# A change to a kernel

A Trainium2 kernel in Tile. Each change is traced through the code before it is run; then its result is given, and at the end why.

## The reference

~~~python
import numpy as np
import jax
import jax.numpy as jnp
def _softmax(x, axis=-1):
    return jax.nn.softmax(x, axis=axis)
def _gelu(x):
    return jax.nn.gelu(x, approximate=True)
def _silu(x):
    return jax.nn.silu(x)
def _sigmoid(x):
    return jax.nn.sigmoid(x)
def _layernorm(x, axis=-1, eps=1e-05):
    m = jnp.mean(x, axis=axis, keepdims=True)
    v = jnp.var(x, axis=axis, keepdims=True)
    return (x - m) / jnp.sqrt(v + eps)
def _scatter_add(tgt, idx, src, axis=0):
    return tgt.at[idx].add(src)
def _segment_sum(src, seg, n):
    return jax.ops.segment_sum(src, seg, n)
kernel_name = 'mk_gnn_preln_d1_gnn_r8_4bba0d'
def setup_inputs(seed: int=0):
    np.random.seed(seed)
    _w = jnp.asarray
    def _rec_inputs():
        import jax
        import jax.numpy as jnp
        _gk = jax.random.key(seed)
        x = -0.000202 + 1 * jax.random.normal(jax.random.fold_in(_gk, 1), (12500, 128), jnp.float32)
        src = jax.random.randint(jax.random.fold_in(_gk, 2), (400000,), 0, 12500, jnp.int32)
        dst = jnp.minimum((12500 * jax.random.uniform(jax.random.fold_in(_gk, 3), (400000,)) ** 2.0).astype(jnp.int32), 99999)
        _o = jnp.argsort(dst, stable=True)
        src = src[_o]
        dst = dst[_o]
        edge_attr_20 = jax.random.uniform(jax.random.fold_in(_gk, 12), (400000, 20), jnp.float32, 0.0, 1)
        edge_weight = jax.random.uniform(jax.random.fold_in(_gk, 13), (400000,), jnp.float32, 0.0, 0.999998)
        return (x, src, dst, edge_attr_20, edge_weight)
    x, src, dst, edge_attr_20, edge_weight = _rec_inputs()
    def _L0_gnn_setup():
        import jax, jax.numpy as jnp
        import numpy as np
        from jax.scipy.special import erf
        N_NODES = 6250
        N_EDGES = 100000
        N_BASIS = 128
        N_RBF = 20
        N_FILT = 128
        def smu(x, alpha=0.01, mu=2.5):
            return ((1 + alpha) * x + (1 - alpha) * x * erf(mu * (1 - alpha) * x)) / 2
        key = jax.random.key(seed)
        ks = jax.random.split(key, 16)
        x = jax.random.normal(ks[0], (N_NODES, N_BASIS), dtype=jnp.float32)
        f_ij = jax.random.uniform(ks[1], (N_EDGES, N_RBF), dtype=jnp.float32)
        rcut_ij = jax.random.uniform(ks[2], (N_EDGES,), dtype=jnp.float32)
        idx_i = jnp.sort(jax.random.randint(ks[3], (N_EDGES,), 0, N_NODES))
        idx_j = jax.random.randint(ks[4], (N_EDGES,), 0, N_NODES)
        s = lambda n: 1.0 / np.sqrt(n)
        W_in2f = jax.random.normal(ks[5], (N_FILT, N_BASIS), dtype=jnp.float32) * s(N_BASIS)
        W_f1 = jax.random.normal(ks[6], (N_FILT, N_RBF), dtype=jnp.float32) * s(N_RBF)
        b_f1 = jnp.zeros((N_FILT,), jnp.float32)
        W_f2 = jax.random.normal(ks[7], (N_FILT, N_FILT), dtype=jnp.float32) * s(N_FILT)
        b_f2 = jnp.zeros((N_FILT,), jnp.float32)
        W_o1 = jax.random.normal(ks[8], (N_BASIS, N_FILT), dtype=jnp.float32) * s(N_FILT)
        b_o1 = jnp.zeros((N_BASIS,), jnp.float32)
        W_o2 = jax.random.normal(ks[9], (N_BASIS, N_BASIS), dtype=jnp.float32) * s(N_BASIS)
        b_o2 = jnp.zeros((N_BASIS,), jnp.float32)
        return dict(x=x, f_ij=f_ij, rcut_ij=rcut_ij, idx_i=idx_i, idx_j=idx_j, W_in2f=W_in2f, W_f1=W_f1, b_f1=b_f1, W_f2=W_f2, b_f2=b_f2, W_o1=W_o1, b_o1=b_o1, W_o2=W_o2, b_o2=b_o2)
    _L0_gnn_all = _L0_gnn_setup()
    _L0_gnn_in = {k: v for k, v in _L0_gnn_all.items() if k in ('W_in2f', 'W_f1', 'b_f1', 'W_f2', 'b_f2', 'W_o1', 'b_o1', 'W_o2', 'b_o2')}
    del _L0_gnn_all
    return {'x': x, 'src': src, 'dst': dst, 'edge_attr_20': edge_attr_20, 'edge_weight': edge_weight, 'L0_gnn_W_in2f': _L0_gnn_in['W_in2f'], 'L0_gnn_W_f1': _L0_gnn_in['W_f1'], 'L0_gnn_b_f1': _L0_gnn_in['b_f1'], 'L0_gnn_W_f2': _L0_gnn_in['W_f2'], 'L0_gnn_b_f2': _L0_gnn_in['b_f2'], 'L0_gnn_W_o1': _L0_gnn_in['W_o1'], 'L0_gnn_b_o1': _L0_gnn_in['b_o1'], 'L0_gnn_W_o2': _L0_gnn_in['W_o2'], 'L0_gnn_b_o2': _L0_gnn_in['b_o2']}
def reference(x, src, dst, edge_attr_20, edge_weight, L0_gnn_W_in2f, L0_gnn_W_f1, L0_gnn_b_f1, L0_gnn_W_f2, L0_gnn_b_f2, L0_gnn_W_o1, L0_gnn_b_o1, L0_gnn_W_o2, L0_gnn_b_o2):
    import jax
    import jax.numpy as jnp
    def _L0_gnn_ref(x, f_ij, rcut_ij, idx_i, idx_j, W_in2f, W_f1, b_f1, W_f2, b_f2, W_o1, b_o1, W_o2, b_o2):
        import jax, jax.numpy as jnp
        import numpy as np
        from jax.scipy.special import erf
        N_NODES = 6250
        N_EDGES = 100000
        N_BASIS = 128
        N_RBF = 20
        N_FILT = 128
        def smu(x, alpha=0.01, mu=2.5):
            return ((1 + alpha) * x + (1 - alpha) * x * erf(mu * (1 - alpha) * x)) / 2
        h = x @ W_in2f.T
        Wij = smu(f_ij @ W_f1.T + b_f1) @ W_f2.T + b_f2
        Wij = Wij * rcut_ij[:, None]
        x_ij = h[idx_j] * Wij
        agg = jax.ops.segment_sum(x_ij, idx_i, num_segments=h.shape[0])
        out = smu(agg @ W_o1.T + b_o1) @ W_o2.T + b_o2
        return out
    h = jnp.maximum(_layernorm(x, axis=-1), 0.0)
    x = x + _L0_gnn_ref(h, edge_attr_20, edge_weight, src, dst, L0_gnn_W_in2f, L0_gnn_W_f1, L0_gnn_b_f1, L0_gnn_W_f2, L0_gnn_b_f2, L0_gnn_W_o1, L0_gnn_b_o1, L0_gnn_W_o2, L0_gnn_b_o2)
    return x
_drawn_inputs = setup_inputs
def setup_inputs(seed=0):
    import zlib
    import numpy as np
    out = dict(_drawn_inputs(seed))
    spreads = {'L0_gnn_b_f1': (0.0, 0.1),
     'L0_gnn_b_f2': (0.0, 0.1),
     'L0_gnn_b_o1': (0.0, 0.1),
     'L0_gnn_b_o2': (0.0, 0.1)}
    factors = {}
    for name, (base, spread) in spreads.items():
        noise = np.random.default_rng([zlib.crc32(name.encode()), seed]).standard_normal(out[name].shape)
        drawn = base * np.exp(spread * noise) if base else spread * noise
        out[name] = jnp.asarray(drawn.astype(out[name].dtype))
    for name, factor in factors.items():
        out[name] = (out[name] * factor).astype(out[name].dtype)
    return out
~~~

## The kernel

This version passes the check below. Parts that the changes do not touch are left out, as marked.

~~~python
import math
from contextlib import ExitStack
import concourse.bass as bass
import concourse.tile as tile
from concourse import mybir
from concourse._compat import with_exitstack
from concourse.masks import make_identity
F32 = mybir.dt.float32
BF = mybir.dt.bfloat16
I32 = mybir.dt.int32
F16 = mybir.dt.float16
AF = mybir.ActivationFunctionType
# ... lines 13 to 15 left out
PSUM = bass.MemoryType.PSUM
P = 128
EPS = 1e-5
ALPHA, MU = 0.01, 2.5
ZS = MU * (1.0 - ALPHA) * math.sqrt(2.0)
GC = (1.0 - ALPHA) / ZS
LIN = ALPHA / GC
SUP = 8
GRP = 4
WIN = 128
PARTS = (59, 59, 59, 59, 48, 37, 27, 27, 16)
SIGMA = 5.8
ROW = P + 1
BIG = 32768.0
ZP = 128
# ... lines 31 to 52 left out
):
    nc = tc.nc
    N, D = x.shape
    R, E = f_t.shape
    NT = E // P
    assert D == P and E % P == 0
    NB = (N + P - 1) // P
# ... lines 60 to 62 left out
    def bin_rows(t, b, n):
        return t[b * P:(b + n) * P, :].rearrange("(b p) f -> p b f", p=P)
    sups = chunks(NT, SUP)
    NS = len(sups)
    eps_of, left = [], NS
# ... lines 68 to 74 left out
    EPOCHS = len(eps_of)
    CAP, ZMIN = [], []
# ... lines 77 to 81 left out
    Q = [c // P for c in CAP]
    ROWS = 2 * max(Q)
    SPAN = [ROWS // q for q in Q]
    assert all(NB * c < 1 << 24 and c < BIG for c in CAP)
    const = ctx.enter_context(tc.tile_pool(name="const", bufs=1))
    dram = ctx.enter_context(tc.tile_pool(name="dram", bufs=1, space=bass.MemoryType.DRAM))
    h_dram = dram.tile([N + WIN, 3 * D], BF, name="h_dram")
    rel_dram = dram.tile([1, E], BF, name="rel_dram")
    bufs = [dram.tile([NB * CAP[k], ROW], F32, name=f"buf{k}") for k in range(EPOCHS)]
# ... lines 91 to 93 left out
    ident = const.tile([P, P], F32, name="ident")
    make_identity(nc, ident)
    eps = const.tile([P, 1], F32, name="eps")
# ... lines 97 to 99 left out
    pcol = const.tile([P, 1], F32, name="pcol")
    nc.gpsimd.iota(pcol, pattern=[[0, 1]], base=0, channel_multiplier=1,
                   allow_small_or_imprecise_dtypes=True)
# ... lines 103 to 107 left out
    nc.vector.tensor_scalar(lift, ident, BIG, None, op0=ALU.mult)
    nc.vector.scalar_tensor_tensor(tri, irow, pcol, lift, op0=ALU.is_gt, op1=ALU.add)
# ... lines 110 to 115 left out
    CH = 4 * P
# ... lines 117 to 121 left out
    hi_b = const.tile([P, NT], BF, name="hi_b")
    lo_b = const.tile([P, NT], BF, name="lo_b")
    w_sb = const.tile([P, NT], F32, name="w_sb")
    base_i = const.tile([1, NS], I32, name="base_i")
    agg = const.tile([P, NB * P], F32, name="agg")
    w_in = const.tile([P, P], F32, name="w_in")
    w_f1 = const.tile([P, P], F32, name="w_f1")
    w_f2 = const.tile([P, P], F32, name="w_f2")
    b2 = const.tile([P, 1], F32, name="b2")
    b2row = const.tile([1, P], F32, name="b2row")
    b1 = const.tile([P, 1], F32, name="b1")
    bz = const.tile([P, 1], F32, name="bz")
    w_o1 = const.tile([P, P], F32, name="w_o1")
    w_o2 = const.tile([P, P], F32, name="w_o2")
    bo2 = const.tile([P, P], F32, name="bo2")
    CB = 2
    zero = const.tile([ZP, CB * max(c - z for c, z in zip(CAP, ZMIN)) * ROW // ZP], F32, name="zero")
    cleans = [(b, n) for b, n in chunks(NB - 1, CB)] + [(NB - 1, 1)]
    def clear(k, c, engine):
        b, n = cleans[c]
        if b == NB - 1:
            m = CAP[k] * ROW // ZP
            rows = bufs[k][b * CAP[k]:(b + 1) * CAP[k], :].rearrange("(p s) r -> p (s r)", p=ZP)
            for o, w in chunks(m, zero.shape[1]):
                engine.dma_start(rows[:, o:o + w], zero[:, :w])
            return None
        m = (CAP[k] - ZMIN[k]) * ROW // ZP
        rows = bufs[k][b * CAP[k]:(b + n) * CAP[k], :].rearrange("(b c) r -> b c r", c=CAP[k])[:, ZMIN[k]:, :]
        return engine.dma_start(rows.rearrange("b (p s) r -> p b (s r)", p=ZP),
                                zero[:, :n * m].rearrange("p (b m) -> p b m", b=n))
    HEAD = 4
    BY = 50
    x_sb = agg.rearrange("p (b d) -> p b d", d=D)
    mv = const.tile([P, NB, 2], F32, name="mv")
    rstd = const.tile([P, NB], F32, name="rstd")
    def stats(pool, b):
        st = pool.tile([P, 6], F32, name="st")
        nc.vector.bn_stats(st, x_sb[:, b, :])
        nc.vector.bn_aggr(mv[:, b, :], st)
    def deviations(a, b):
        nc.scalar.activation(rstd[:, a:b], mv[:, a:b, 1], AF.Sqrt, bias=eps)
        nc.vector.reciprocal(rstd[:, a:b], rstd[:, a:b])
    def rows_of_h(b, n, xn, xt, left, hs, psum):
        def normed():
            for j in range(n):
                nc.vector.tensor_scalar(xn[:, j], x_sb[:, b + j, :], mv[:, b + j, 0:1], rstd[:, b + j:b + j + 1],
                                        op0=ALU.subtract, op1=ALU.mult)
        def turned():
            pt = kept[0] = psum("pt")
            for j in range(n):
                nc.tensor.transpose(pt[:, j, :], xn[:, j], ident)
        def cut():
            nc.scalar.activation(xt[:, :n], kept[0][:, :n], AF.Relu)
        def product():
            ph = kept[0] = psum("ph")
            for j in range(n):
                nc.tensor.matmul(ph[:, j, :], xt[:, j, :], w_in, start=True, stop=True)
        def first_part():
            nc.scalar.activation(hs[:, :n, 0, :], kept[0][:, :n], AF.Copy)
            nc.vector.tensor_sub(left[:, :n], kept[0][:, :n], hs[:, :n, 0, :])
        def other_parts():
            nc.scalar.activation(hs[:, :n, 1, :], left[:, :n], AF.Copy)
            nc.vector.tensor_sub(hs[:, :n, 2, :], left[:, :n], hs[:, :n, 1, :])
            nc.sync.dma_start(h_dram[b * P:(b + n) * P, :].rearrange("(b p) d -> p b d", p=P),
                              hs[:, :n].rearrange("p n k d -> p n (k d)"))
        kept = [None]
        return [normed, turned, cut, product, first_part, other_parts]
    units = [(b, n, P) for b, n in chunks(NB - 1, GRP)] + [(NB - 1, 1, LASTB)]
# ... lines 190 to 192 left out
    def old_rows(unit, xr, queue):
        b, n, rows = unit
        if rows == P:
            queue.dma_start(xr[:, :n, :], bin_rows(x, b, n))
        else:
            queue.dma_start(xr[:rows, 0, :], x[b * P:N, :])
    def with_bias(unit, xr, engine):
        b, n, rows = unit
        engine.tensor_add(xr[:rows, :n], xr[:rows, :n], bo2[:rows].unsqueeze(1).to_broadcast([rows, n, P]))
    def half(unit, po, ge):
        w = width(unit)
        nc.tensor.matmul(po[:, :w], w_o1, agg[:, unit[0] * P:unit[0] * P + w], start=True, stop=True)
        nc.scalar.activation(ge[:, :w], po[:, :w], AF.Gelu, scale=ZS, bias=bz)
    def bent(unit, po, ge, sm):
        w = width(unit)
        nc.vector.scalar_tensor_tensor(sm[:, :w], po[:, :w], LIN, ge[:, :w], op0=ALU.mult, op1=ALU.add)
    def rest(unit, sm, py):
        b, n, rows = unit
        for j in range(n):
            nc.tensor.matmul(py[:rows, j, :], sm[:, j * P:j * P + rows], w_o2, start=True, stop=True)
    def stored(unit, py, xr, ys, queue):
        b, n, rows = unit
        nc.vector.tensor_add(ys[:rows, :n], py[:rows, :n], xr[:rows, :n, :])
        if rows == P:
            queue.dma_start(bin_rows(out, b, n), ys[:, :n])
        else:
            queue.dma_start(out[b * P:N, :], ys[:rows, 0])
    with tc.tile_pool(name="ld", bufs=4) as ld, \
            tc.tile_pool(name="edge", bufs=2) as edge, \
            tc.tile_pool(name="cnt", bufs=3) as cnt, \
            tc.tile_pool(name="msg", bufs=6) as msg, \
            tc.tile_pool(name="row", bufs=4) as rowp, \
            tc.tile_pool(name="ps2", bufs=2, space=PSUM) as ps2, \
            tc.tile_pool(name="ps1", bufs=1, space=PSUM) as ps1, \
            tc.manual_schedule(engines={ET.PE, ET.DVE, ET.Activation, ET.SP}):
        irow_ps = ps1.tile([P, GRP * P], F32, name="irow_ps")[:, 0:P]
# ... lines 229 to 236 stand in the diff
        def bank(name):
            return ps2.tile([P, GRP, P], F32, name="pg")
        def head_of(c):
            a, n = c * CH, min(CH, NT - c * CH)
# ... lines 241 to 250 stand in the diff
            def fetched():
                nc.sync.dma_start(di, dst_col[:, a:a + n])
                nc.sync.dma_start(si, src_col[:, a:a + n])
# ... lines 254 to 259 stand in the diff
                flat = pb.rearrange("p j e -> p (j e)")[:, :m * SUP].rearrange("p (s t) -> p s t", t=SUP)
                nc.tensor.matmul(flat, ones1, base_f[:, :m].unsqueeze(2).to_broadcast([1, m, SUP]),
                                 start=True, stop=True)
            def lowered():
                nc.vector.tensor_sub(rel, rel, kept[0].rearrange("p j e -> p (j e)")[:, :n])
            def turned():
                pd = kept[0] = bank("pd")
                for j, (o, w) in enumerate(cells):
                    nc.tensor.transpose(pd[:w, j, :], rel[:, o:o + w], ident)
            def written():
                w = cells[-1][1]
                whole = len(cells) - (w < P)
                if whole:
                    nc.scalar.activation(rb[:, :whole], kept[0][:, :whole], AF.Copy)
                    nc.sync.dma_start(rel_dram[0, a * P:(a + whole * P) * P].rearrange("(c t e) -> t c e", t=P, e=P),
                                      rb[:, :whole])
                if w < P:
                    nc.scalar.activation(rb[:w, whole], kept[0][:w, whole], AF.Copy)
                    nc.sync.dma_start(rel_dram[0, (a + whole * P) * P:(a + n) * P].rearrange("(t e) -> t e", e=P),
                                      rb[:w, whole])
            def limits():
                nc.vector.tensor_reduce(lh[:, 0, c:c + 1], rel, op=ALU.min, axis=AX.X)
                nc.vector.tensor_reduce(lh[:, 1, c:c + 1], rel, op=ALU.max, axis=AX.X)
            def bounded():
                most = edge.tile([1, 1], F32, name="most")
                nc.vector.tensor_reduce(most, base_f[:, :early], op=ALU.max, axis=AX.X)
# ... lines 286 to 326 stand in the diff
        epoch = [k for k, (a, n) in enumerate(eps_of) for _ in range(n)]
        first = {a * PER: k for k, (a, n) in enumerate(eps_of)}
        loaded, onehot, bins_of, slots, hidden, taken = {}, {}, {}, {}, {}, {}
        def load(s):
            if s >= NS:
                return
            t0, nt = sups[s]
            e0, n = t0 * P, nt * P
# ... lines 335 to 346 stand in the diff
            at = nc.sync.value_load(base_i[0:1, s:s + 1], min_val=0, max_val=N)
            nc.sync.dma_start(hw, h_dram[bass.ds(at, WIN), :])
            loaded[s] += (hw,)
        def pick(s):
            if s >= NS:
                return
            n = sups[s][1] * P
            oh = edge.tile([P, SUP * P], BF, name="oh", bufs=3)
            nc.vector.tensor_scalar(oh[:, :n], loaded[s][1][:, :n], pcol, None, op0=ALU.is_equal)
# ... lines 356 to 361 stand in the diff
            t, n = groups[g]
            po = cnt.tile([P, GRP, NB], F16, name="po")
            nc.vector.tensor_tensor(po[:, :n], irow_ps[:, :NB].unsqueeze(1).to_broadcast([P, n, NB]),
                                    hi_b[:, t:t + n].unsqueeze(2).to_broadcast([P, n, NB]), op=ALU.is_equal)
            co = cnt.tile([P, GRP + 1, NB], F16, name="co")
# ... lines 367 to 373 stand in the diff
                pl, cl, nl = last.pop(0)
                nc.vector.tensor_add(co[:, 0], cl[:, nl - 1], pl[:, nl - 1])
            more = g + 1 in first or g + 1 in (NG, BY)
            for j in range(1, n + more):
                nc.vector.tensor_add(co[:, j], co[:, j - 1], po[:, j - 1])
            last[0] = (po, co, n)
            bins_of[g] = (po, co)
        counts = {}
        def count(g):
            if g >= NG:
                return
            n = groups[g][1]
            po, co = bins_of.pop(g)
            pc = ps1.tile([P, GRP, P], F32, name="pc")[:, :, 0:NB]
            nc.tensor.matmul(pc[:, :n], ones_h, co[:, :n], start=True, stop=False)
            nc.tensor.matmul(pc[:, :n], tri, po[:, :n], start=False, stop=True)
            counts[g] = pc
            if g + 1 == BY:
                pt = ps1.tile([P, GRP * P], F32, name="ph")[:, :NB]
                nc.tensor.matmul(pt, ones_h, co[:, n], start=True, stop=True)
                mm = cnt.tile([P, 2], F32, name="mm")
                nc.vector.tensor_reduce(mm[:, 0:1], pt[:, :NB - 1], op=ALU.max, axis=AX.X)
                nc.vector.tensor_scalar(bad[:, 3:4], mm[:, 0:1], float(ZMIN[0]), None, op0=ALU.is_gt)
            if g + 1 in first or g + 1 == NG:
                k = epoch[g // PER]
                pt = ps1.tile([P, GRP, P], F32, name="ph")[:, 0, :NB]
# ... lines 400 to 402 left out
                nc.vector.tensor_reduce(mm[:, 1:2], pt[:, :NB - 1], op=ALU.min, axis=AX.X)
                i = 4 + 2 * k
                nc.vector.tensor_scalar(bad[:, i:i + 1], mm[:, 0:1], float(CAP[k]), None, op0=ALU.is_gt)
                nc.vector.tensor_scalar(bad[:, i + 1:i + 2], mm[:, 1:2], float(ZMIN[k]), None, op0=ALU.is_lt)
        def read(g):
            if g >= NG:
                return
            n = groups[g][1]
            sl = cnt.tile([P, GRP], F32, name="sl")
            pc = counts.pop(g)
            for j in range(n):
                jk = cnt.tile([P, NB], F32, name="jk")
                nc.scalar.activation(jk, pc[:, j], AF.Relu, bias=nbig, accum_out=sl[:, j:j + 1])
            slots[g] = sl
        def number(g):
            if g >= NG:
                return
            (t, n), k = groups[g], epoch[g // PER]
            t0, hic = begins[k]
            ix = cnt.tile([P, GRP], I32, name="ix", bufs=8)
            nc.vector.scalar_tensor_tensor(ix[:, :n], slots.pop(g)[:, :n], float(CAP[k] - 1), hic[:, t - t0:t - t0 + n],
# ... lines 424 to 426 left out
        def hide(g):
            if g >= NG or g // PER >= SOON:
                return
            n = groups[g][1] * P
            o = g % PER * GRP * P
            pu = ps1.tile([P, GRP * P], F32, name="pu")
            nc.tensor.matmul(pu[:, :n], w_f1, loaded[g // PER][0][:, o:o + n], start=True, stop=True)
            units_of[g] = pu
        def bend(g):
            if g >= NG or g // PER >= SOON:
                return
            n = groups[g][1] * P
            ge = edge.tile([P, GRP * P], F32, name="ge")
            nc.scalar.activation(ge[:, :n], units_of[g][:, :n], AF.Gelu, scale=ZS)
            hidden[g] = ge
        def smooth(g):
            if g >= NG or g // PER >= SOON:
                return
            n = groups[g][1] * P
            sm = edge.tile([P, GRP * P], F32, name="sm")
            nc.vector.scalar_tensor_tensor(sm[:, :n], units_of.pop(g)[:, :n], LIN, hidden[g][:, :n],
                                           op0=ALU.mult, op1=ALU.add)
            hidden[g] = sm
        rows_of = {}
        def gather(g):
            if g >= NG:
                return
            n = groups[g][1] * P
            o = g % PER * GRP * P
            oh, hw = onehot[g // PER], loaded[g // PER][2]
            ph = ps1.tile([P, GRP * P], F32, name="ph")
            for q in range(3):
                nc.tensor.matmul(ph[:, :n], hw[:, q * D:(q + 1) * D], oh[:, o:o + n], start=(q == 0), stop=(q == 2))
            rows_of[g] = ph
        def take(g):
            if g >= NG or g // PER >= SOON:
                return
            n = groups[g][1] * P
            hg = edge.tile([P, GRP * P], F32, name="hg")
            nc.scalar.activation(hg[:, :n], rows_of[g][:, :n], AF.Copy)
            rows_of[g] = hg
        pws = {}
        def weigh(g):
            if g >= NG or g // PER >= SOON:
                return
            n = groups[g][1] * P
            pw = ps1.tile([P, GRP * P], F32, name="pw")
            nc.tensor.matmul(pw[:, :n], w_f2, hidden.pop(g)[:, :n], start=True, stop=True)
            pws[g] = pw
# ... lines 476 to 481 left out
        def ahead_load(g):
            s = g // PER
            t0, nt = sups[s]
# ... lines 485 to 501 left out
        def ahead_weigh(g):
            n = groups[g][1] * P
            pw = ps1.tile([P, GRP * P], F32, name="pw")
            nc.tensor.matmul(pw[:, :n], w_f2, hidden.pop(g)[:, :n], start=True, stop=True)
            pws[g] = pw
        def ahead_keep(g):
            n = groups[g][1] * P
            o = g % PER * GRP * P
            wx = edge.tile([P, GRP * P], F32, name="ge")
            nc.scalar.activation(wx[:, :n], pws.pop(g)[:, :n], AF.Copy)
            nc.sync.dma_start(filters[g // PER - SOON][:, o:o + n], wx[:, :n])
        mixed = {}
        def mix(g):
            if g >= NG:
                return
            n = groups[g][1] * P
            mt = edge.tile([P, GRP * P], F32, name="mt")
            if g // PER >= SOON:
                o = g % PER * GRP * P
                pws[g] = loaded[g // PER][0][:, o:o + n]
            nc.vector.scalar_tensor_tensor(mt[:, :n], pws.pop(g)[:, :n], b2, rows_of.pop(g)[:, :n],
                                           op0=ALU.add, op1=ALU.mult)
            mixed[g] = mt
        def turn(g):
            n = groups[g][1]
            pt = ps1.tile([P, GRP, P], F32, name="pt")
            mt = mixed.pop(g)
            for j in range(n):
                nc.tensor.transpose(pt[:, j, :], mt[:, j * P:(j + 1) * P], ident)
            mixed[g] = pt
        def send(g):
            t, n = groups[g]
            ms = msg.tile([P, GRP, ROW], F32, name="ms")
            nc.vector.tensor_copy(ms[:, :n, P], lo_b[:, t:t + n])
            pt = mixed.pop(g)
            for j in range(n):
                nc.scalar.activation(ms[:, j, 0:P], pt[:, j], AF.Copy, scale=w_sb[:, t + j:t + j + 1])
            k, ix = epoch[g // PER], taken.pop(g)
            for j in range(n):
                i = nc.gpsimd.indirect_dma_start(
                    out=bufs[k][:, :], out_offset=bass.IndirectOffsetOnAxis(ap=ix[:, j:j + 1], axis=0),
# ... lines 543 to 551 left out
        for k in range(EPOCHS):
            cs = list(range(-(-NB // SPAN[k])))
# ... lines 554 to 557 left out
        def fetch(k, c):
# ... lines 559 to 561 left out
            n = min(SPAN[k], NB - b)
            rw = rowp.tile([P, ROWS, ROW], F32, name="rw")
            nc.sync.dma_start(rw[:, :n * Q[k]].rearrange("p (b q) r -> p b (q r)", b=n),
                              bufs[k][b * CAP[k]:(b + n) * CAP[k], :].rearrange("(b p q) r -> p b (q r)", b=n, p=P))
            rows_in[c] = rw
        def choose(k, c):
# ... lines 568 to 570 left out
            m = min(SPAN[k], NB - b) * Q[k]
            se = rowp.tile([P, ROWS, P], F32, name="se", bufs=2)
            nc.vector.tensor_tensor(se[:, :m], irow_ps.unsqueeze(1).to_broadcast([P, m, P]),
                                    rows_in[c][:, :m, P:P + 1].to_broadcast([P, m, P]), op=ALU.is_equal)
            sel[c] = se
        def add(k, b, q):
# ... lines 577 to 584 left out
                             stop=(q == Q[k] - 1))
            if q < Q[k] - 1:
                return
            if i == SPAN[k] - 1 or b == NB - 1:
                rows_in.pop(c), sel.pop(c)
                fetch(k, behind(k, c, AHEAD))
            if g == GRP - 1 or b == NB - 1:
                dst = agg[:, (b - g) * P:(b + 1) * P]
                src = pgs[0][:, :g + 1].rearrange("p b n -> p (b n)")
                if k == 0:
                    nc.vector.tensor_copy(dst, src)
                else:
                    nc.vector.tensor_add(dst, dst, src)
        AHEAD = 4
        def begin(k):
            for c in order_of[k][:AHEAD]:
                fetch(k, c)
        def parts(k, upto):
            nonlocal done
            while done < upto:
# ... lines 605 to 654 stand in the diff
            nc.vector.tensor_scalar(w_o2, w_o2, GC, None, op0=ALU.mult)
            nc.vector.tensor_scalar(bz, b1, ZS, None, op0=ALU.mult)
            nc.vector.tensor_scalar(b1w, onesb, b1, LIN, op0=ALU.mult, op1=ALU.mult)
            pb1 = bank("pb1")[:, 0, :]
            nc.tensor.matmul(pb1, b1w, w_o2, start=True, stop=True)
            nc.vector.tensor_add(bo2, bo2, pb1)
        def named(make, names):
            box = {}
            def run(name, begin):
                if begin:
                    box.update(make())
                box[name]()
            return [lambda name=name, i=i: run(name, i == 0) for i, name in enumerate(names)]
        def old_piece(a, n):
            for b, m in chunks(n, n if a + n < NB else n - 1):
                if a + b < NB - 1:
                    nc.sync.dma_start(x_sb[:, a + b:a + b + m, :], bin_rows(x, a + b, m))
                else:
                    nc.sync.dma_start(x_sb[:LASTB, NB - 1, :], x[(NB - 1) * P:N, :])
        def rows_unit(b, n):
            rw = rowp.tile([P, ROWS, ROW], F32, name="rw")
            four = [rw[:, j * GRP:(j + 1) * GRP, 0:P] for j in range(3)]
            return dict(enumerate(rows_of_h(b, n, *four, parts_tile(), bank)))
# ... lines 678 to 684 stand in the diff
            if loads:
                steps.append(loads.pop(0))
            for f in mine:
# ... lines 688 to 694 stand in the diff
        units_of_rows = [named(lambda b=b, n=n: rows_unit(HEAD + b, n), range(6)) for b, n in chunks(NB - HEAD, GRP)]
        for i in range(0, len(units_of_rows), 2):
            for pair in zip(*units_of_rows[i:i + 2]):
                steps += pair
        steps.append(output_bias)
        steps.append(lambda: nc.vector.memset(fx, 1.0))
        steps.append(lambda: ahead_load(ahead[0]))
        COUNT = len(steps)
# ... lines 703 to 710 stand in the diff
            s = g // PER
# ... lines 712 to 717 stand in the diff
                cleared = 0
            if g < BY:
                while at_first < min(len(cleans) - 1, -(-(g - 5) * (len(cleans) - 1) // (BY - 12))):
                    apart(clear(0, at_first, nc.sync), "filled", "cleared")
                    at_first += 1
            elif k + 1 < EPOCHS:
                past = BY if k == 0 else 0
                upto = min(len(cleans), -(-(i + 1 - past) * len(cleans) // (ng - 4 - past)))
                while cleared < upto:
                    clear(k + 1, cleared, nc.sync)
                    cleared += 1
            if k and i == 0:
                work = [(b, q) for b in range(NB) for q in range(Q[k - 1])]
                done = 0
            if k and i == 1:
                begin(k - 1)
            if k and i == WAIT - 2:
                choose(k - 1, 0)
            lo = hi = 0
            if k and i >= WAIT:
                load_of = [2.5 * (g0 + j in ahead_of) + 2.5 * (g0 + j - 1 in ahead_of) for j in range(WAIT, ng)]
                even = (len(work) + sum(load_of)) / (ng - WAIT)
                def upto_group(j):
                    return len(work) if j == ng else min(len(work), max(0, round(even * (j - WAIT) - sum(load_of[:j - WAIT]))))
# ... lines 742 to 745 left out
            step()
# ... lines 747 to 749 left out
            weigh(g + 1)
# ... lines 751 to 754 left out
            step()
            hide(g + 2)
            bend(g + 2)
# ... lines 758 to 763 left out
            smooth(g + 2)
            if g % PER == 0:
                pick((g + 4) // PER)
            bins(g + 3)
# ... lines 768 to 770 left out
            step()
            assert k == 0 or taken_steps == COUNT
# ... lines 773 to 775 left out
        small = [u for u in units if u[0] >= NB // GRP * GRP]
        row_of, ready, opened, smoothed, summed = [], [], [], [], []
        wanted = small + [u for u in units if u not in small]
        def ask():
            if wanted:
                unit = wanted.pop(0)
                name = ("hg", "mt")[len(wanted) % 2]
                xr = edge.tile([P, GRP * P], F32, name=name).rearrange("p (b d) -> p b d", b=GRP)
# ... lines 784 to 790 left out
        def first_half():
            unit = ready.pop(0)
            po = ps1.tile([P, GRP * P], F32, name=other(0, ("pu", "ph")))
            ge = edge.tile([P, GRP * P], F32, name="ge")
            half(unit, po, ge)
            opened.append((unit, po, ge))
        def between():
            unit, po, ge = opened.pop(0)
            sm = edge.tile([P, GRP * P], F32, name="sm")
            bent(unit, po, ge, sm)
            smoothed.append((unit, sm))
        def second_half():
            unit, sm = smoothed.pop(0)
            py = ps1.tile([P, GRP, P], F32, name=other(1, ("pw", "pt")))
            rest(unit, sm, py)
            summed.append((unit, py))
        def store():
            unit, py = summed.pop(0)
            was, xr = row_of.pop(0)
            assert was == unit
            stored(unit, py, xr, msg.tile([P, GRP, ROW], F32, name="ms")[:, :, 0:P], nc.sync)
            ask()
        for _ in range(4):
            ask()
        for c in order_of[k]:
            for b in range(c * SPAN[k], min(NB, (c + 1) * SPAN[k])):
# ... lines 817 to 838 left out
    with tc.tile_pool(name="fps", bufs=1, space=PSUM) as fps:
# ... lines 840 to 851 left out
    with tc.If(flag > 0):
        with tc.tile_pool(name="gl", bufs=1) as gl, tc.tile_pool(name="gps", bufs=1, space=PSUM) as gps:
# ... lines 854 to 859 left out
            before = gl.tile([P, P], F32, name="before")
            nc.vector.tensor_scalar(before, irow, pcol, None, op0=ALU.is_lt)
            fb = gl.tile([R + 1, P], F32, name="gfb")
            nc.vector.memset(fb, 1.0)
            with tc.For_i(0, NT, 1) as t:
# ... lines 865 to 896 left out
                pw = gps.tile([P, P], F32, name="gpw")
# ... lines 898 to 922 left out
        with tc.tile_pool(name="gfin", bufs=1) as fin, tc.tile_pool(name="gfps", bufs=1, space=PSUM) as fps:
# ... lines 924 to 970 left out
~~~

## The check

Each version is built for the chip and then run in the instruction-level simulator with its race detector on. The run must end, and the outputs must be finite and agree with the reference within bounds. A version can fail by a data race, a semaphore race, a deadlock, NaN or inf, wrong values, a read of memory that it has not written, or a refusal by the build. The simulator fills memory that was never written with NaN and refuses most reads of bytes that still belong to an earlier tile. Tile gives a tile its slot at its first write; tiles of one tag take their slots in the order in which the code first writes them, while other ready work may be reordered; a deadlock over slots is found when the kernel is built.

## Change 1, to the kernel above

~~~diff
--- before.py
+++ after.py
@@ -229,8 +229,9 @@
         nc.vector.tensor_copy(irow_ps, irow)
         NF = 4
         fbufs = [ld.tile([P, SUP * P], F32, name=f"f{i}", bufs=1) for i in range(NF)]
-        def fill(i):
-            nc.vector.memset(fbufs[i], 1.0)
+        def fill(i, engine):
+            engine.memset(fbufs[i], 1.0)
+        FEW = 3 * SUP
         def parts_tile():
             return edge.tile([P, GRP, 3, D], BF, name="hs")
         early = eps_of[0][1] + 3
@@ -241,10 +242,8 @@
             s0, m = a // SUP, (n + SUP - 1) // SUP
             rw = rowp.tile([P, ROWS, ROW], F32, name="rw").rearrange("p q r -> p (q r)")
             di, si, rel = rw[:, 0:n].bitcast(I32), rw[:, CH:CH + n].bitcast(I32), rw[:, 2 * CH:2 * CH + n]
-            if c:
-                rb = parts_tile()[:, :, 0, :]
-            else:
-                rb = edge.tile([P, SUP * P], BF, name="oh", bufs=3)[:, :CH].rearrange("p (j e) -> p j e", e=P)
+            rb = parts_tile()[:, :, 0, :]
+            z = 0 if c else FEW
             base_f = edge.tile([1, CH // SUP], F32, name="base_f")
             cells = [(j * P, min(P, n - j * P)) for j in range((n + P - 1) // P)]
             kept = [None]
@@ -254,6 +253,8 @@
             def based():
                 nc.vector.tensor_copy(base_i[:, s0:s0 + m], di[0:1, 0:n:SUP])
                 nc.vector.tensor_copy(base_f[:, :m], base_i[:, s0:s0 + m])
+                if c == 0:
+                    nc.vector.memset(base_f[:, :FEW // SUP], 0.0)
                 nc.vector.tensor_copy(rel, di)
             def spread():
                 pb = kept[0] = bank("pb")
@@ -286,41 +287,52 @@
                 nc.vector.tensor_scalar(bad[0:1, 2:3], most, float(HEAD * P - WIN), None, op0=ALU.is_gt)
                 nc.vector.tensor_scalar(base_i[:, :early], base_f[:, :early], float(HEAD * P - WIN), None, op0=ALU.min)
             def binned():
-                nc.vector.tensor_scalar(di, si, 7, None, op0=ALU.arith_shift_right)
-                nc.vector.tensor_copy(hi_b[:, a:a + n], di)
+                nc.vector.tensor_scalar(di[:, z:], si[:, z:], 7, None, op0=ALU.arith_shift_right)
+                nc.vector.tensor_copy(hi_b[:, a + z:a + n], di[:, z:])
             def placed():
-                nc.vector.tensor_scalar(di, si, P - 1, None, op0=ALU.bitwise_and)
-                nc.vector.tensor_copy(lo_b[:, a:a + n], di)
+                nc.vector.tensor_scalar(di[:, z:], si[:, z:], P - 1, None, op0=ALU.bitwise_and)
+                nc.vector.tensor_copy(lo_b[:, a + z:a + n], di[:, z:])
             return dict(fetched=fetched, based=based, spread=spread, lowered=lowered, turned=turned, written=written,
                         limits=limits, bounded=bounded, binned=binned, placed=placed)
         one = head_of(0)
+        ds = edge.tile([P, FEW], I32, name="ds", bufs=1)
+        ss = edge.tile([P, FEW], I32, name="ss", bufs=1)
+        dsf = edge.tile([P, FEW], F32, name="dsf", bufs=1)
+        h_first = const.tile([P, 1, 3, D], BF, name="h_first")
+        nc.sync.dma_start(ds, dst_col[:, 0:FEW])
+        nc.scalar.dma_start(x_sb[:, 0:1, :], bin_rows(x, 0, 1))
+        nc.sync.dma_start(ss, src_col[:, 0:FEW])
+        nc.scalar.dma_start(w_in, w_in_t)
+        fill(0, nc.vector)
+        nc.gpsimd.memset(w_f1, 0.0)
+        nc.gpsimd.dma_start(w_f1[0:R, :], w_f1_t)
+        nc.gpsimd.dma_start(w_f1[R:R + 1, :], b_f1)
+        nc.sync.dma_start(fbufs[0][0:R, :], f_t[:, 0:SUP * P])
+        nc.scalar.dma_start(x_sb[:, 1:HEAD, :], bin_rows(x, 1, HEAD - 1))
+        nc.gpsimd.dma_start(w_f2, w_f2_t)
+        nc.gpsimd.dma_start(b2, b_f2.rearrange("o p -> p o"))
         one["fetched"]()
-        nc.scalar.dma_start(x_sb[:, 0:HEAD, :], bin_rows(x, 0, HEAD))
-        nc.scalar.dma_start(w_in, w_in_t)
-        nc.vector.memset(w_f1, 0.0)
-        nc.scalar.dma_start(w_f1[0:R, :], w_f1_t)
-        nc.scalar.dma_start(w_f1[R:R + 1, :], b_f1)
-        nc.scalar.dma_start(w_f2, w_f2_t)
-        nc.scalar.dma_start(b2, b_f2.rearrange("o p -> p o"))
-        nc.scalar.dma_start(w_sb[:, 0:CH], w_col[:, 0:CH])
+        nc.gpsimd.dma_start(w_sb[:, 0:CH], w_col[:, 0:CH])
+        fill(1, nc.gpsimd)
+        nc.gpsimd.memset(zero, 0.0)
+        clear(0, len(cleans) - 1, nc.gpsimd)
+        fill(2, nc.gpsimd)
         zr = edge.tile([P, 3 * D], BF, name="zr", bufs=1)
-        nc.vector.memset(zr, 0.0)
-        nc.scalar.dma_start(h_dram[NB * P:N + WIN, :], zr[:N + WIN - NB * P, :])
-        for i in range(NF):
-            fill(i)
-        nc.vector.memset(zero, 0.0)
-        clear(0, len(cleans) - 1, nc.scalar)
-        spare = const.tile([P, 1], F32, name="spare")
-        nc.scalar.activation(spare, eps, AF.Sqrt)
+        nc.gpsimd.memset(zr, 0.0)
+        nc.gpsimd.dma_start(h_dram[NB * P:N + WIN, :], zr[:N + WIN - NB * P, :])
+        fill(3, nc.gpsimd)
+        nc.gpsimd.memset(x_sb[:, NB - 1, :], 0.0)
+        spare = const.tile([P, 2], F32, name="spare")
+        nc.scalar.activation(spare[:, 0:1], eps, AF.Sqrt)
         def late_loads():
-            nc.vector.memset(x_sb[:, NB - 1, :], 0.0)
-            nc.vector.memset(w_sb[:, CH:CH + 1], 0.0)
-            nc.gpsimd.dma_start(w_sb[:, CH:NT], w_col[:, CH:NT])
-            nc.gpsimd.dma_start(w_o1, w_o1_t)
-            nc.gpsimd.dma_start(w_o2, w_o2_t)
-            nc.gpsimd.dma_start(b1, b_o1.rearrange("o p -> p o"))
-            nc.gpsimd.dma_start(b2row, b_f2)
-            nc.gpsimd.dma_start(bo2, b_o2.to_broadcast([P, P]))
+            nc.sync.dma_start(w_sb[:, CH:NT], w_col[:, CH:NT])
+            nc.sync.dma_start(w_o1, w_o1_t)
+        def later_loads():
+            nc.sync.dma_start(w_o2, w_o2_t)
+            nc.sync.dma_start(b1, b_o1.rearrange("o p -> p o"))
+        def last_loads():
+            nc.sync.dma_start(b2row, b_f2)
+            nc.sync.dma_start(bo2, b_o2.to_broadcast([P, P]))
         groups = [(t0 + a, g) for t0, nt in sups for a, g in chunks(nt, GRP)]
         NG = len(groups)
         PER = SUP // GRP
@@ -335,12 +347,20 @@
             fb = fbufs[s % NF]
             if s >= SOON:
                 nc.sync.dma_start(fb[:, :n], filters[s - SOON][:, :n])
-            elif s > 2:
+            elif s > 0:
                 nc.sync.dma_start(fb[0:R, :n], f_t[:, e0:e0 + n])
+            loaded[s] = (fb,)
+            if s > 3:
+                targets(s)
+        def targets(s):
+            t0, nt = sups[s]
+            e0, n = t0 * P, nt * P
             rb = ld.tile([P, SUP * P], BF, name="rbc")
             nc.sync.dma_start(rb[:, :n], rel_dram[:, e0:e0 + n].to_broadcast([P, n]))
-            loaded[s] = (fb, rb)
-            if s > 2:
+            loaded[s] += (rb,)
+            if s < FEW // SUP:
+                loaded[s] += (h_first.rearrange("p b k d -> p (b k d)"),)
+            else:
                 window(s)
         def window(s):
             hw = ld.tile([P, 3 * D], BF, name="hw")
@@ -356,6 +376,9 @@
             onehot[s] = oh
         last = {}
         begins = {}
+        def tiles_of(k):
+            g = eps_of[k][0] * PER
+            return sum(groups[i][1] for i in range(g, min(g + eps_of[k][1] * PER, NG)))
         def bins(g):
             if g >= NG:
                 return
@@ -367,7 +390,7 @@
             if g in first:
                 k = first[g]
                 nc.vector.memset(co[:, 0], 0.0)
-                m = sum(groups[i][1] for i in range(g, min(g + eps_of[k][1] * PER, NG)))
+                m = FEW if g == 0 else tiles_of(k)
                 begins[k] = (t, cnt.tile([P, max(n for _, n in eps_of) * SUP], F32, name="hic", bufs=2))
                 nc.vector.tensor_scalar(begins[k][1][:, :m], hi_b[:, t:t + m], float(CAP[k]), None, op0=ALU.mult)
             else:
@@ -605,50 +628,82 @@
                 add(k, *work[done])
                 done += 1
         WAIT = 4
-        for s in range(3):
-            nc.sync.dma_start(fbufs[s][0:R, :], f_t[:, s * SUP * P:(s + 1) * SUP * P])
-        one["based"]()
-        one["spread"]()
-        one["bounded"]()
-        one["lowered"]()
-        one["turned"]()
-        one["written"]()
-        for s in range(3):
+        def few_bins():
+            nc.vector.tensor_scalar(ds, ss, 7, None, op0=ALU.arith_shift_right)
+            nc.vector.tensor_copy(hi_b[:, 0:FEW], ds)
+            nc.vector.tensor_scalar(ds, ss, P - 1, None, op0=ALU.bitwise_and)
+            nc.vector.tensor_copy(lo_b[:, 0:FEW], ds)
+        def other_starts():
+            m = tiles_of(0)
+            nc.vector.tensor_scalar(begins[0][1][:, FEW:m], hi_b[:, FEW:m], float(CAP[0]), None, op0=ALU.mult)
+        def spread_group(g):
+            pb = bank("pb")
+            for j in range(GRP):
+                t = g * GRP + j
+                nc.tensor.transpose(pb[:, j, :], dsf[:, t:t + 1].to_broadcast([P, P]), ident)
+            return pb.rearrange("p j e -> p (j e)")
+        def pick_group(g, pb):
+            nc.vector.tensor_scalar(onehot[0][:, g * GRP * P:(g + 1) * GRP * P], pb, pcol, None, op0=ALU.is_equal)
+        def single_bank(name):
+            return ps1.tile([P, GRP, P], F32, name=name)
+        nc.vector.tensor_copy(dsf, ds)
+        pb0 = spread_group(0)
+        pd = ps1.tile([P, GRP * P], F32, name="pw")
+        nc.tensor.transpose(pd[:FEW, 0:P], dsf, ident)
+        stats(edge, 0)
+        few = edge.tile([FEW, P], BF, name="few", bufs=1)
+        nc.scalar.activation(few, pd[:FEW, 0:P], AF.Copy)
+        nc.sync.dma_start(rel_dram[0, 0:FEW * P].rearrange("(t e) -> t e", e=P), few)
+        few_bins()
+        deviations(0, 1)
+        rw = rowp.tile([P, ROWS, ROW], F32, name="rw")
+        normed, turned, shorn, product, first_part, other_parts = rows_of_h(
+            0, 1, *[rw[:, j * GRP:(j + 1) * GRP, 0:P] for j in range(3)], h_first, single_bank)
+        normed()
+        turned()
+        onehot[0] = edge.tile([P, SUP * P], BF, name="oh", bufs=3)
+        pick_group(0, pb0)
+        shorn()
+        loaded[0] = (fbufs[0], None, h_first.rearrange("p b k d -> p (b k d)"))
+        hide(0)
+        nc.vector.tensor_scalar(w_f2, w_f2, GC, None, op0=ALU.mult)
+        for b in range(1, HEAD):
+            stats(edge, b)
+        deviations(1, HEAD)
+        nc.scalar.activation(spare[:, 1:2], eps, AF.Gelu)
+        product()
+        bins(0)
+        for s in (1, 2):
             load(s)
-        nc.vector.tensor_scalar(w_f2, w_f2, GC, None, op0=ALU.mult)
-        for b in range(HEAD):
-            stats(edge, b)
-        deviations(0, HEAD)
-        rw = rowp.tile([P, ROWS, ROW], F32, name="rw")
-        for step in rows_of_h(0, HEAD, *[rw[:, j * GRP:(j + 1) * GRP, 0:P] for j in range(3)], parts_tile(), bank):
-            step()
-        for s in range(3):
-            window(s)
-        late_loads()
-        one["binned"]()
-        bins(0)
-        hide(0)
+        first_part()
         bend(0)
+        other_parts()
         smooth(0)
-        hide(1)
-        bend(1)
-        weigh(0)
+        pb1 = spread_group(1)
         count(0)
         read(0)
-        one["placed"]()
-        pick(0)
         gather(0)
         number(0)
         take(0)
+        weigh(0)
         mix(0)
+        for s in (1, 2):
+            targets(s)
         turn(0)
         send(0)
-        smooth(1)
+        hide(1)
+        bend(1)
+        pick_group(1, pb1)
         bins(1)
         count(1)
+        smooth(1)
         read(1)
         pick(1)
         bins(2)
+        rw = rowp.tile([P, ROWS, ROW], F32, name="rw")
+        heads = rows_of_h(1, HEAD - 1, *[rw[:, j * GRP:(j + 1) * GRP, 0:P] for j in range(3)], parts_tile(), bank)
+        opening = [one["based"], heads[0], one["spread"], heads[1], one["lowered"], heads[2], one["turned"], heads[3],
+                   one["written"], heads[4], one["bounded"], heads[5], one["binned"], other_starts]
         cleared = at_first = done = 0
         work = []
         def output_bias():
@@ -678,7 +733,7 @@
         PIECE = 12
         loads = [lambda a=a, n=n: old_piece(HEAD + a, n) for a, n in chunks(NB - HEAD, PIECE)]
         single = [lambda b=b: stats(edge, b) for b in range(HEAD, NB)]
-        steps = [one["limits"], loads.pop(0)]
+        steps = [one["placed"], loads.pop(0), one["limits"]]
         for c in range(1, NC):
             mine = named(lambda c=c: head_of(c),
                          ("fetched", "based", "spread", "lowered", "turned", "written", "binned", "placed", "limits"))
@@ -688,7 +743,7 @@
                 steps.append(f)
                 if c > 1:
                     steps.append(single.pop(0))
-        steps += loads
+        steps += loads + [late_loads, later_loads, last_loads]
         for i in range(0, len(single), 2):
             steps.append(lambda two=single[i:i + 2]: [f() for f in two])
         steps.append(lambda: deviations(HEAD, NB))
@@ -703,8 +758,13 @@
         taken_steps = slot = 0
         def step():
             nonlocal taken_steps, slot
+            if opening:
+                for _ in range(2):
+                    if opening:
+                        opening.pop(0)()
+                return
             slot += 1
-            while taken_steps < COUNT and taken_steps * 3 * (eps_of[0][1] * PER - 12) < slot * COUNT:
+            while taken_steps < COUNT and taken_steps * 3 * (eps_of[0][1] * PER - 15) < slot * COUNT:
                 steps[taken_steps]()
                 taken_steps += 1
         for g in range(NG):
@@ -712,6 +772,9 @@
             k = epoch[s]
             g0, ng = eps_of[k][0] * PER, min(eps_of[k][1] * PER, NG - eps_of[k][0] * PER)
             i = g - g0
+            if g == 2:
+                assert len(opening) == 2
+                targets(3)
             if g % PER == 0:
                 load(s + 3)
             if i == 0:
~~~

### Trace

1. Hunks in order.
 - `fill(i, engine)` and `FEW = 3 * SUP` = 24 tiles.
 - `head_of(0)`: `rb` moves from tag `oh` to tag `hs`, offset `z` = 24 is added, and `base_f[:, :3]` is zeroed.
 - Startup: new tiles `ds`, `ss`, `dsf`, `few`, `h_first`; loads and memsets move to GpSimd; late loads become three steps on SP.
 - `load` is split into `load` and `targets`; supertiles 0 to 2 use `h_first` instead of `hw`.
 - `bins` fills `hic` only up to 24 at first; `other_starts` fills the rest.
 - The prologue is rewritten with `spread_group`, `pick_group`, and PSUM tags `pg`, `pw`, `pt`, `ph`.
 - `opening` holds 14 closures, run two per `step()`. The pace constant goes from 12 to 15, and `targets(3)` is called at g == 2.

2. Sizes. NT = 400000/128 = 3125, NS = 391, NB = 98. CH = 512 and the first chunk has n = 512, m = 64. Epoch 0 has 59 supertiles, so 118 groups, and early = 62, which fits `base_f` of width 64.

3. Do the first 24 tiles really fall in h rows 0 to 127? They hold 3072 sorted edges, quantile 0.0077. With `uniform ** 2 * 12500` the largest target is about 0.7, so the targets are about 0. With base zero, `rel` equals `dst`, and `h_first` holds rows 0 to 127 (`rows_of_h(0, 1, ...)`). The limits taken later from `rel` use the same zero base. They agree.

4. Is the first one-hot oriented correctly? `nc.tensor.transpose(pb[:, j, :], dsf[:, t:t + 1].to_broadcast([P, P]), ident)` has input[p, f] = dst[p], so pb[f, p] = dst[p]. `pick_group` compares with `pcol`, row f. The result is onehot[f, e] = (dst[e] == f), as `pick` gives. All of `dsf` is written by `tensor_copy(dsf, ds)` before. Input and output are fp32, and the small integers are exact. On a zero column step in a transposed operand, the Trainium skill's matmul page gives a fast-weight-load step range that includes 0 and excludes fp32 from that path; it names no prohibition here. Whether the builder accepts the broadcast is not printed, and remains a small risk.

5. Does `few_bins` destroy `ds` too early? It overwrites `ds` with shifted `ss`, but `dsf` is copied earlier on the same DVE order and both transposes read `dsf`. The later write of `lo_b` converts `ds` after the second overwrite. Tile orders these. Columns 0 to 23 of `hi_b` and `lo_b` are complete before `bins(0)` and `send(0)`.

6. DRAM `rel_dram`: `few` writes edges 0 to 3071, and `targets(1)`, `targets(2)` read 1024 to 3071. Then `written` in `opening` writes 0 to 65535, of which it overwrites 0 to 3071 with the same values. `few` precedes the reads in the trace, and the overwrite follows them. DMA issue order alone is no completion order by the Trainium skill's DMA page, but these are accesses to a Tile DRAM tile, whose RAW and WAR dependencies get semaphores.

7. `opening` count by hand. Three printed `step()` calls per trip. Trip g = 0 pops six: based, normed, spread, turned, lowered, cut. Trip g = 1 pops six: turned, product, written, first_part, bounded, other_parts. At g = 2 two remain, `binned` and `other_starts`; the assertion holds unless an omitted line adds a step. The factor 3 in the pace formula fits three.

8. `targets(3)` at g = 2 reads `rel_dram` (written, index 8), `base_i` (bounded, index 10) and `h_dram` (other_parts, index 11). All are issued by then. Could its window leave the written rows? `bounded` caps base at 512 − 128 = 384, so rows up to 511. Rows 0 to 127 come from `h_first`'s `other_parts`, and rows 128 to 511 from `heads`. `load(3)` at g = 0 sets `loaded[3] = (fb,)`, so `+=` finds it. `load(4)` then runs `targets(4)` at the same trip. `pick(3)` follows at g = 2.

9. Late bins. `bins(g + 3)` first needs tile 24 at bins(6), g = 3. `binned` and `other_starts` run in the first `step()` of g = 2. `placed` is steps[0]: the next call has slot = 1 and 0 < COUNT, so it runs in g = 2. `send(6)` reads lo_b[24] later. `number` for group 6 reads `hic[:, 24:28]`, filled. Closed by `other_starts` over `[FEW:m]`, m = 59·8 = 472.

10. Tuples. `loaded[0] = (fbufs[0], None, ...)`: `pick(0)` is never called, `hide` uses index 0 and `gather` index 2, a [128, 384] view. For s = 1, 2, `load` then `targets` give (fb, rb, h_first) before `pick(1)` and `pick(2)`.

11. PSUM slots. `pg` has two: pb0 freed by `pick_group(0, pb0)`, pb1 by `pick_group(1, pb1)`. In `opening`: pb, then pt; `lowered` frees pb before pd, and `cut` frees pt before ph. Never three live. `pw` holds pd until the copy to `few`, then `weigh(0)`. `pt` is freed by `shorn` before `turn(0)`. `ph` is freed by `first_part` before `gather(0)`. `pu` of group 0 is freed by `smooth(0)` before `hide(1)`. Is there a cycle in the fixed orders? PE: spread, pd, turned, hide(0), product, spread 1, count, gather, weigh, turn, hide(1), count(1). DVE's mix(0) comes after take and weigh, and pick_group(1) after mix; nothing in PE before mix needs pick_group(1), since pb1 takes the other slot. No cycle appears.

12. SBUF slots. Tag `hs` (2): `one`'s rb is first written at `written`, `heads`' at first_part, then chunk 1. Tag `rw` (4): `one`, the first block, `heads`, chunk 1 make four; the first block's is done by then. Tag `oh` (3) loses one user. Growth is `h_first` 768 bytes, `few` 256, three strips of 96, plus padding. CAP is not printed, so the total cannot be formed.

13. Moved memsets. `w_f1` is zeroed, then rows 0 to 20 are loaded, all before `hide(0)`. `fill(1..3)` precede `load(1..3)` in the trace, so the memsets do not overwrite the loaded rows; row R keeps 1.0, as these loads write only `fb[0:R, :n]`. `x_sb[:, NB - 1, :]` is zeroed before `old_piece`. The GpSimd targets are SBUF, which is legal; the skill's ban is on PSUM only. `clear(0, last, nc.gpsimd)` follows the memset of `zero` and precedes every scatter into `bufs[0]`; `apart` and the scatter's extra lines are left out, so only the overlap of the tracked tile supports that order.

14. Late loads. `w_sb[:, 512:]` is first needed at group 128. Steps end by slot 3·(118 − 15) = 309; epoch 0 supplies 354 − 7 = 347. `w_o2`, `b1`, `b2row` and `bo2` are loaded before `output_bias` in the step list. The removed `w_sb[:, CH:CH + 1]` memset leaves nothing unwritten, as the load covers it.

15. Names: unpacking binds `turned`, `product` and others in the outer scope; `turn` and `first` stay untouched, and inner closures have their own. No printed later use collides.

16. Weighing: no fault was found. The riskiest new access is `targets(3)`'s window read of `h_dram` with a register base, closed by `assert len(opening) == 2` right before it, which places `bounded` and `other_parts` earlier. Remaining doubt lies in SBUF space, the broadcast transpose and the hidden scatter ordering. The forecast is that this version passes.

Verdict before the run: it passes the check (chance of passing: 80 in 100).

### Result

The version passed the check. It also gave the right result on a Trainium2 chip.

## Why change 1 passed

A near version gave wrong values:

~~~text
output 0 (12500, 128): relative error 2.075e-02 (under 2e-2 is asked for); farthest at (7689, 94): 2.8818726539611816 for 3.916377067565918
~~~

From that version to this one:

~~~diff
--- before.py
+++ after.py
@@ -322,8 +322,8 @@
         nc.gpsimd.dma_start(h_dram[NB * P:N + WIN, :], zr[:N + WIN - NB * P, :])
         fill(3, nc.gpsimd)
+        nc.gpsimd.memset(x_sb[:, NB - 1, :], 0.0)
         spare = const.tile([P, 2], F32, name="spare")
         nc.scalar.activation(spare[:, 0:1], eps, AF.Sqrt)
         def late_loads():
-            nc.vector.memset(x_sb[:, NB - 1, :], 0.0)
             nc.sync.dma_start(w_sb[:, CH:NT], w_col[:, CH:NT])
             nc.sync.dma_start(w_o1, w_o1_t)
~~~

The place where the near version breaks is the zeroing of `x_sb[:, NB - 1, :]`. `old_piece` fills only `x_sb[:LASTB, NB - 1, :]`, 84 rows (12500 − 97·128), so the other 44 need the memset, and it must come first. In the kernel before the change, `late_loads()` was called in the prologue, ahead of every step in `steps`. The change moves it to `steps += loads + [late_loads, later_loads, last_loads]`, behind all loads of x.

The near version still had the memset inside `late_loads`. Tile keeps two writes of the same bytes in code order, so the zeros landed on the 84 loaded rows. Statistics of that block follow in the list, giving mean 0 and variance 0; `normed` then gives 0, finite because of `eps`, and h is zero for nodes 12416 to 12499.

Edges with those targets lose their messages: about 1 − sqrt(12416/12500) = 0.34 % of 400000, near 1350 edges. That fits a finite relative error of 2.075e-02, just over 2e-2, with a far miss at one row. That row 7689 receives such an edge is likely, not printed.

Here `nc.gpsimd.memset(x_sb[:, NB - 1, :], 0.0)` stands in the prologue, before any `old_piece`. The deciding rule, program order of overlapping writes, comes from the code and Tile's WAW tracking.

The trace in hindsight. The forecast was right. Step 13 decided it: "`x_sb[:, NB - 1, :]` is zeroed before `old_piece`" is exactly what separates the two versions, though it quotes no ordering line. Step 14 looked at the new place of `late_loads` only for later readers. Step 16 put the greatest risk on `targets(3)`; the near run failed elsewhere. Recounted: 309 and 347 slots, group 128, and 84 valid rows in the last block. Left-out lines bear on step 7's three calls per trip, step 12's space and step 13's scatter ordering. The pass settles build space and acceptance of the broadcast transpose; the separate chip run shows the right result there."}

To carry over. When an initialising memset sits in a helper that a change moves into a deferred step list, check that it still comes before the partial load into the same tile: Tile keeps the written order, so a late memset erases the data without a race.
